# A change to a kernel

A Trainium2 kernel in raw Bass. Each change is traced through the code before it is run; then its result is given, and at the end why.

## The inputs

From the reference program:

~~~python
kernel_name = 'mk_gnn_resnorm_d4_gnn_r32_01cf53'
~~~

The reference program's inputs, by name, type and shape:

~~~text
x: float32 [1024, 512]
src: int32 [32768]
dst: int32 [32768]
edge_attr_8: float32 [32768, 8]
L0_gnn_Wq: float32 [512, 512]
L0_gnn_bq: float32 [512]
L0_gnn_Wk: float32 [512, 512]
L0_gnn_bk: float32 [512]
L0_gnn_Wv: float32 [512, 512]
L0_gnn_bv: float32 [512]
L0_gnn_Wo: float32 [512, 512]
L0_gnn_bo: float32 [512]
L0_gnn_ln1_g: float32 [512]
L0_gnn_ln1_b: float32 [512]
L0_gnn_ln2_g: float32 [512]
L0_gnn_ln2_b: float32 [512]
L0_gnn_W1: float32 [512, 1024]
L0_gnn_b1: float32 [1024]
L0_gnn_W2: float32 [1024, 512]
L0_gnn_b2: float32 [512]
L1_gnn_w_self: float32 [512, 512]
L1_gnn_w_neigh: float32 [512, 512]
L1_gnn_bias: float32 [512]
L1_gnn_gamma: float32 [512]
L1_gnn_beta: float32 [512]
L2_gnn_W_l: float32 [512, 512]
L2_gnn_b_l: float32 [512]
L2_gnn_W_r: float32 [512, 512]
L2_gnn_gamma: float32 [512]
L2_gnn_beta: float32 [512]
L3_gnn_W_self: float32 [512, 512]
L3_gnn_W_neigh: float32 [512, 512]
L3_gnn_bias: float32 [512]
L3_gnn_gamma: float32 [512]
L3_gnn_beta: float32 [512]
~~~

## The kernel

This version passes the check below. Parts that the changes do not touch are left out, as marked.

~~~python
import concourse.bass as bass
from concourse import mybir
from contextlib import ExitStack
N = 1024
C = 512
E = 32768
H = 8
D = C // H
HID = 1024
P = 128
NB = N // P
KC = C // P
HC = HID // P
HALF = 512
EPP = E // P
GT = 4
GE = GT * P
NG = 72
NT = NG * GT
RW = 2 + H
EPS = 1e-5
NEG = -1.0e30
NBANK = 8
DVE_TILES = 2
def gnn(nc, x, src, dst, edge_attr_8, Wq, bq, Wk, bk, Wv, bv, Wo, bo, ln1_g, ln1_b, ln2_g, ln2_b,
# ... lines 26 to 31 left out
    ALU = mybir.AluOpType
    ACT = mybir.ActivationFunctionType
    AX = mybir.AxisListType
    with ExitStack() as ctx:
        def sb(name, shape, dt=f32):
            return ctx.enter_context(nc.sbuf_tensor(name, shape, dt))
        def sem(name):
            return ctx.enter_context(nc.semaphore(name))
        X = sb("X", [P, NB, C])
        HR = sb("HR", [P, NB, C])
        TR = sb("TR", [P, KC, N])
        W = sb("W", [P, 16, C])
        KV = sb("KV", [P, 8192])
        CT = sb("CT", [P, NB, N])
        recs = sb("recs", [P, NT, RW])
        PR = sb("PR", [P, 2048])
        PV = sb("PV", [P, EPP * RW])
        VEC = sb("VEC", [P, 8, C])
# ... lines 50 to 53 left out
        ident = sb("ident", [P, P])
        ident_b = sb("ident_b", [P, P], bf16)
        ones = sb("ones", [P, P])
        bcol = sb("bcol", [P, 2 * KC + HC])
        bq8 = sb("bq8", [P, KC])
        dst_i = sb("dst_i", [P, NT], i32)
        row_i = sb("row_i", [P, EPP], i32)
        small = sb("small", [P, 16, 8])
# ... lines 62 to 82 left out
        prob = sb("prob", [P, 2, GT, H])
        Lacc = sb("Lacc", [P, NB, H])
        Z = KV[:, 0:4096].rearrange("p (b c) -> p b c", b=NB)
        QT = KV[:, 4096:6144].bitcast(bf16).rearrange("p (k n) -> p k n", k=KC)
        KTr = KV[:, 6144:8192].bitcast(bf16).rearrange("p (k n) -> p k n", k=KC)
        kvr = KV[:, :].rearrange("p (g j w) -> p g j w", g=2, j=GT)
        hidT = KV[:, :].rearrange("p (k n) -> p k n", k=HC)
        XT = KV[:, 0:4096].rearrange("p (k n) -> p k n", k=KC)
        SQ = KV[:, 4096:8192].rearrange("p (b c) -> p b c", b=NB)
# ... lines 92 to 99 left out
        kvst = PR[:, :].rearrange("p (s w) -> p s w", s=2)
# ... lines 101 to 106 left out
        pv = [PV[:, 0:2048].rearrange("p (j c) -> p j c", j=GT), W[:, 0:4, :]]
        Qs = W[:, 4:16, :].rearrange("p s c -> p (s c)").bitcast(bf16).rearrange(
            "p (s b c) -> p s b c", s=3, b=NB)
        tmpq = recs[:, 0:205, :].rearrange("p t r -> p (t r)")
# ... lines 111 to 119 left out
        ps = ctx.enter_context(nc.psum_tensor("ps", [P, NBANK, C], f32))
# ... lines 121 to 124 left out
        def kv_count(g, a):
            return g * 8 + (16 - 8 * a)
        ld_edges, ld_x, ld_vec, ld_w = sem("ld_edges"), sem("ld_x"), sem("ld_vec"), sem("ld_w")
        group_in = [sem("group_in0"), sem("group_in1")]
        filler_made, filler_stored, order_made = sem("filler_made"), sem("filler_stored"), sem("order_made")
        consts, dve_consts, attr_put = sem("consts"), sem("dve_consts"), sem("attr_put")
        dve_chain = sem("dve_chain")
# ... lines 132 to 138 left out
        tile_full, dve_drained, act_drained = sem("tile_full"), sem("dve_drained"), sem("act_drained")
        q_split = sem("q_split")
        kv_stored = [sem("kv_stored0"), sem("kv_stored1")]
        wt_loaded, wt_stored = [sem("wt_loaded0"), sem("wt_loaded1")], [sem("wt_stored0"), sem("wt_stored1")]
# ... lines 143 to 154 left out
        q_ps, c_ps, prod_done = sem("q_ps"), sem("c_ps"), sem("prod_done")
# ... lines 156 to 160 left out
        ld_vec2, ld_vec3, ld_vec4 = sem("ld_vec2"), sem("ld_vec3"), sem("ld_vec4")
        onorm, z2_rows, x_rows, mean_drained = sem("onorm"), sem("z2_rows"), sem("x_rows"), sem("mean_drained")
        centred, squared, bn_var, bn_std = sem("centred"), sem("squared"), sem("bn_var"), sem("bn_std")
        x_biased = sem("x_biased")
        rc_made, degree_put, bn_sums = sem("rc_made"), sem("degree_put"), sem("bn_sums")
        stored = sem("stored")
        order = []
        first = {}
        def part(name, count, engine):
            first[name] = len(order)
            order.extend([engine] * count)
        part("WT0", 12, "act")
        part("zT", 8, "act")
        part("WT12", 4, "act")
        part("K", 8, "dve")
        part("V", 8, "dve")
        part("WT16", 8, "act")
        part("KT", 8, "act")
        part("QT", 8, "act")
        part("order", 1, "dve")
        part("Q", 8, "dve")
        part("oT", 8, "act")
        part("wo", 8, "dve")
        for half in range(2):
# ... lines 185 to 197 left out
        def wt_tile(m):
            start = 0 if m < 12 else 12 if m < 16 else 16
            return first[f"WT{start}"] + m - start
        def h_tile(layer, b):
            return first["h2_rest"] + b - 1 if layer == 2 and b else first[f"h{layer}"] + b
        def drains(n):
            return order[:n + 1].count(order[n])
        def drained(n):
            return {"act": act_drained, "dve": dve_drained, "mean": mean_drained}[order[n]]
        def ln_sizes(which):
            return {"out2": [(0, 2), (2, 4), (4, 6), (6, 8)], "out3": [(0, 2), (2, 4), (4, 6), (6, 7), (7, 8)]}.get(
                which, [(0, NB // 2), (NB // 2, NB)])
        block = ctx.enter_context(nc.Block())
        @block.sync
        def _(sp):
# ... lines 213 to 216 left out
            def load_natural(m):
                w = (l1_ws, l1_wn, l2_wr, l2_wl, l3_ws, l3_wn)[m]
                sp.dma_start(wnat[m % 2], w.rearrange("(k p) c -> p k c", p=P)).then_inc(wt_loaded[m % 2], 16)
# ... lines 220 to 223 left out
                         recs[:, :, :].rearrange("p t r -> p (t r)")).then_inc(filler_stored, 16)
            for s, v in enumerate((ln1_g, ln1_b, bk, bv, bq)):
                sp.dma_start(VEC[:, s, :], v.rearrange("(o c) -> o c", o=1).to_broadcast([P, C])).then_inc(ld_vec, 16)
            for at, v, k in ((0, bq, KC), (KC, bk, KC), (2 * KC, b1, HC)):
                sp.dma_start(bcol[:, at:at + k], v.rearrange("(k p) -> p k", p=P),
                             allow_slow_non_contiguous=True).then_inc(ld_vec, 16)
            for s, w in ((4, Wk), (8, Wv), (0, Wq)):
                sp.dma_start(W[:, s:s + 4, :], w.rearrange("(k p) c -> p k c", p=P)).then_inc(ld_w, 16)
            def store_transposed(m):
                sp.wait_ge(act_drained, drains(wt_tile(4 * m + 3)))
                sp.dma_start(weights_t[m].rearrange("(k p) c -> p k c", p=P), wtr[m % 2]).then_inc(wt_stored[m % 2], 16)
            for m in range(4):
                store_transposed(m)
                load_natural(m + 2)
            for b in range(NB):
                sp.wait_ge(dve_drained, drains(first["K"] + 2 * b + 1))
                sp.dma_start(kv_table[b * P:(b + 1) * P, :], kvst[:, b % 2, :]).then_inc(kv_stored[b % 2], 16)
            store_transposed(4)
            store_transposed(5)
            sp.wait_ge(q_split, NB)
            sp.wait_ge(dve_drained, drains(first["order"]))
            def load_group(k, a, wait=True):
                g = sp.value_load(order_i[0:1, bass.ds(k, 1)], min_val=0, max_val=NG - 1)
                if wait:
                    sp.wait_ge(group_in[a], (k - a) * 8)
                sp.dma_start(recs[:, bass.ds(g * GT, GT), :],
                             records.rearrange("(p t) r -> p t r", p=P)[:, bass.ds(g * GT, GT), :]).then_inc(group_in[a], 16)
            def scattered(n):
                for a in range(2):
                    sp.wait_ge(scat[a], n * (16 * 8))
# ... lines 254 to 278 left out
            def load_wt(layer, slots):
                for m, s in enumerate(slots):
                    sp.dma_start(W[:, s:s + 4, :], weights_t[2 * (layer - 1) + m].rearrange(
                        "(k p) c -> p k c", p=P)).then_inc(ld_l[layer - 1], 16)
# ... lines 283 to 300 left out
        def _(pool):
# ... lines 302 to 313 left out
            def scatter_tiles(t0, a, k):
                nc.gpsimd.tensor_copy(stage_rec[:, a, :, :], rec_src[:, bass.ds(t0, 8), :]).then_inc(staged, 1)
                nc.gpsimd.tensor_copy(stage_row[:, a, :], row_i[:, bass.ds(t0, 8)]).then_inc(staged, 1)
                pool.wait_ge(staged, k)
                pool.sem_inc(pool_go, 1)
                for j in range(8):
                    nc.gpsimd.indirect_dma_start(
                        out=records[:, :], out_offset=bass.IndirectOffsetOnAxis(ap=stage_row[:, a, j:j + 1], axis=0),
                        in_=stage_rec[:, a, j, :], in_offset=None).then_inc(scat[a], 16)
# ... lines 323 to 334 left out
            def gather(g, a, k, wait=True):
                if wait:
                    for j in range(GT):
                        pool.wait_ge(kv_in[a][j], (g - a) * 8)
                nc.gpsimd.tensor_copy(idx[:, a, :], dst_i[:, bass.ds(g * GT, GT)]).then_inc(idx_ready, 1)
                pool.wait_ge(idx_ready, k)
                pool.sem_inc(pool_go, 1)
                for j in range(GT):
                    if wait and j == 0:
                        pool.wait_ge(pv_made, g - 1)
                        pool.sem_inc(pool_go, 1)
                    if wait and j >= DVE_TILES:
                        pool.wait_ge(act_pv_made, (g - 2) * (GT - DVE_TILES) + (j - DVE_TILES + 1))
                        pool.sem_inc(pool_go, 1)
                    nc.gpsimd.indirect_dma_start(
                        out=kvr[:, a, j, :], out_offset=None, in_=kv_table[:, :],
                        in_offset=bass.IndirectOffsetOnAxis(ap=idx[:, a, j:j + 1], axis=0)).then_inc(kv_in[a][j], 16)
            for a in range(2):
                pool.wait_ge(kv_stored[a], 16 * NB // 2)
            pool.wait_ge(recs_int, 1)
            pool.wait_ge(tile_full, first["zT"] + 8)
            gather(0, 0, 1, wait=False)
            pool.wait_ge(smm, NB * H)
            gather(1, 1, 2, wait=False)
            with pool.Fori(2, NG - 1, 2) as g:
                for a in range(2):
                    gather(g + a, a, g + (a + 1))
            pool.wait_ge(rc_made, 1)
            for b in range(NB):
                last = nc.gpsimd.tensor_tensor(CT[:, b, :], CT[:, b, :], inv_degree[:, :], ALU.mult)
            last.then_inc(cn_ready, 1)
            pool.wait_ge(ld_vec4, 32)
            pool.wait_ge(tile_full, h_tile(3, 0) + 1)
            for b in range(NB):
                nc.gpsimd.tensor_tensor(X[:, b, :], X[:, b, :], VEC[:, 2, :], ALU.add).then_inc(x_biased, 1)
        @block.scalar
        def _(act):
# ... lines 372 to 374 left out
            def root(lo, hi):
                roots[0] += 1
                act.wait_ge(ln_var, roots[0])
                nc.scalar.activation(std[:, lo:hi], var_e[:, lo:hi], ACT.Sqrt).then_inc(ln_std, 1)
            def drain(n, dest, func=None, **kw):
                act.wait_ge(tile_full, n + 1)
                if func is None:
                    nc.scalar.copy(dest, ps[:, n % NBANK, :]).then_inc(act_drained, 1)
                else:
                    nc.scalar.activation(dest, ps[:, n % NBANK, :], func, **kw).then_inc(act_drained, 1)
            def drain_T(name, dest):
                for m in range(2 * KC):
                    half, k = m // KC, m % KC
                    drain(first[name] + m, dest[:, k, half * HALF:(half + 1) * HALF])
            def drain_weights(lo, hi):
                for m in range(lo, hi):
                    if m >= 8 and m % 4 == 0:
                        act.wait_ge(wt_stored[m // 4 % 2], 16 * (m // 8))
                    drain(wt_tile(m), wtr[m // 4 % 2][:, m % 4, :])
            drain_weights(0, 8)
            root(0, NB // 2)
            drain_weights(8, 12)
            root(NB // 2, NB)
            drain_T("zT", TR)
            drain_weights(12, 24)
            for a in range(2):
                act.wait_ge(wt_stored[a], 48)
            act.wait_ge(ld_vec, 128)
            for name, dest, b0, scale in (("KT", KTr, bcol[:, KC:2 * KC], 1.0), ("QT", QT, bq8, float(D) ** -0.5)):
                if name == "QT":
                    act.wait_ge(dve_consts, 2)
                for m in range(2 * KC):
                    half, k = m // KC, m % KC
                    drain(first[name] + m, dest[:, k, half * HALF:(half + 1) * HALF], ACT.Identity,
                          bias=b0[:, k:k + 1], scale=scale)
            def distances(g, done, used, at=None):
                if used is not None:
                    act.wait_ge(used, g)
                tiles = recs[:, bass.ds((g if at is None else at) * GT, GT), :]
                for j in range(GT):
                    last = nc.scalar.activation(dist[:, j, :], iota_c[:, 0:P], ACT.Abs, bias=tiles[:, j, 0:1], scale=1.0)
                last.then_inc(done, 1)
                act.wait_ge(done, g + 1)
            act.wait_ge(dve_drained, drains(first["Q"] + NB - 1))
            def count_sources(g, a, wait=True, late=True):
                at = act.value_load(order_i[0:1, bass.ds(g, 1)], min_val=0, max_val=NG - 1)
                act.wait_ge(group_in[a], kv_count(g, a))
                distances(g, csrc_dist, csrc_oh if late else None, at)
                if wait:
                    act.wait_ge(cmm, g - 1)
                nc.scalar.activation(oh_b[:, a, :, :], dist[:, :, :], ACT.Relu, bias=1.0, scale=-1.0).then_inc(csrc_oh, 1)
            count_sources(0, 0, wait=False, late=False)
            count_sources(1, 1, wait=False)
            with act.Fori(2, NG - 1, 2) as g:
                for a in range(2):
                    count_sources(g + a, a)
            def edge_sources(g, a, wait=True, head=False):
                distances(g, src_dist, None if head else oh_made)
                if wait:
                    act.wait_ge(ohf_made, g - 1)
                nc.scalar.activation(oh_b[:, a, :, :], dist[:, :, :], ACT.Relu, bias=1.0, scale=-1.0).then_inc(oh_made, 1)
            def sources_f(g, a, wait=True):
                if wait:
                    act.wait_ge(agg_done, g - 1)
                nc.scalar.copy(oh_f[:, a, :, :], oh_b[:, a, :, :]).then_inc(ohf_made, 1)
            def onehots(g, a):
                act.wait_ge(ohT_ps, g + 1)
                nc.scalar.copy(ohT[:, a, :, :], psb[:, 0:GE].rearrange("p (j n) -> p j n", j=GT)).then_inc(ohT_sb, 1)
            def exps(g, a):
                act.wait_ge(z_made, g + 1)
                nc.scalar.activation(prob[:, a, :, :].rearrange("p j h -> p (j h)"), zsc[:, a, :],
                                     ACT.Exp).then_inc(p_made, 1)
            def act_values(g, a):
                act.wait_ge(p_made, g + 1)
                for j in range(DVE_TILES, GT):
                    for h in range(H):
                        last = nc.scalar.activation(pv[a][:, j, h * D:(h + 1) * D], kvr[:, a, j, C + h * D:C + (h + 1) * D],
                                                    ACT.Copy, scale=prob[:, a, j, h:h + 1])
                    last.then_inc(act_pv_made, 1)
            act.wait_ge(cmm, NG)
            act.wait_ge(csrc_oh, NG)
            edge_sources(0, 0, wait=False, head=True)
            edge_sources(1, 1, wait=False)
            onehots(0, 0)
            def edge_step(g, a, wait=True, copies=True, sources=True):
                if copies:
                    onehots(g + 1, 1 - a)
                sources_f(g, a, wait)
                if sources:
                    edge_sources(g + 2, a)
                exps(g, a)
                act_values(g, a)
# ... lines 467 to 476 left out
            for half in range(2):
# ... lines 478 to 480 left out
                if half == 0:
                    root(NB // 2, NB)
                for k in range(HC):
                    drain(first[f"hidT{half}"] + k, hidT[:, k, cols], ACT.Silu, bias=bcol[:, 2 * KC + k:2 * KC + k + 1])
            for lo, hi in ln_sizes("out"):
                root(lo, hi)
            for layer in (1, 2, 3):
# ... lines 488 to 502 left out
        def _(dve):
            chain = [0]
            def link(ins):
                chain[0] += 1
                ins.then_inc(dve_chain, 1)
                dve.wait_ge(dve_chain, chain[0])
# ... lines 509 to 561 left out
            def ln_stats(source, lo, hi):
                for b in range(lo, hi):
                    last = vec.bn_stats(stats[:, b, :], source[:, b, :])
                link(last)
                for b in range(lo, hi):
                    last = vec.bn_aggr(mv[:, b, :], stats[:, b, :])
                link(last)
                roots[0] += 1
                vec.tensor_scalar(var_e[:, lo:hi], mv[:, lo:hi, 1:2].rearrange("p b o -> p (b o)"), EPS, None,
                                  ALU.add).then_inc(ln_var, 1)
                dve.wait_ge(ln_std, roots[0])
                link(vec.reciprocal(rstd[:, lo:hi], std[:, lo:hi]))
            def ln_apply(dest, source, b):
                return vec.tensor_scalar(dest[:, b, :], source[:, b, :], mv[:, b, 0:1], rstd[:, b:b + 1],
                                         ALU.subtract, ALU.mult)
            def phased(lo, hi, *steps):
                for step in steps[:-1]:
                    for b in range(lo, hi):
                        last = step(b)
                    link(last)
                return steps[-1]
            dve.wait_ge(ld_x, 16)
            dve.wait_ge(ld_vec, 128)
            vec.tensor_scalar(bq8[:, :], bcol[:, 0:KC], float(D) ** -0.5, None, ALU.mult).then_inc(dve_consts, 1)
            for lo, hi in ln_sizes("ln1"):
                ln_stats(X, lo, hi)
                last_step = phased(lo, hi,
# ... lines 589 to 596 left out
                link(vec.scalar_tensor_tensor(gblk[:, :], iota_g[:, :], end8[:, b:b + 1], gblk[:, :],
                                              ALU.is_ge, ALU.add))
            vec.tensor_copy(gblk_i[:, :], gblk[:, :]).then_inc(gtab, 1)
            for b in range(NB):
                dve.wait_ge(tile_full, first["K"] + 2 * b + 1)
                if b >= 2:
                    dve.wait_ge(kv_stored[b % 2], 16 * (b // 2))
                vec.tensor_tensor(kvst[:, b % 2, 0:C], ps[:, (first["K"] + 2 * b) % NBANK, :], VEC[:, 2, :],
                                  ALU.add).then_inc(dve_drained, 1)
                dve.wait_ge(tile_full, first["K"] + 2 * b + 2)
                vec.tensor_tensor(kvst[:, b % 2, C:2 * C], ps[:, (first["K"] + 2 * b + 1) % NBANK, :], VEC[:, 3, :],
                                  ALU.add).then_inc(dve_drained, 1)
            dve.wait_ge(attr_put, 1)
            full, step_f = ctf[:, 0:2048], ctf[:, 2048:4096]
            full_bt = full.rearrange("p (b t) -> p b t", b=NB)
# ... lines 612 to 650 left out
                if b < NB - 2:
                    link(last)
            last.then_inc(order_made, 1)
            link(vec.memset(CT[:, :, :], 0.0))
            n = first["order"]
            dve.wait_ge(tile_full, n + 1)
            vec.tensor_copy(order_i[:, :], ps[0:1, n % NBANK, 0:2 * NG]).then_inc(dve_drained, 1)
            dve.wait_ge(filler_stored, 16)
            for b in range(NB):
                n = first["Q"] + b
                q0, q1 = tmpq[:, 0:C], tmpq[:, C:2 * C]
                dve.wait_ge(tile_full, n + 1)
                chain[0] += 1
                vec.tensor_tensor(q0, ps[:, n % NBANK, :], VEC[:, 4, :], ALU.add).then_inc(dve_drained, 1)
                dve.wait_ge(dve_drained, drains(n))
                chain[0] -= 1
                link(vec.tensor_scalar(q0, q0, float(D) ** -0.5, None, ALU.mult))
                link(vec.tensor_copy(Qs[:, 0, b, :], q0))
                link(vec.tensor_tensor(q1, q0, Qs[:, 0, b, :], ALU.subtract))
                link(vec.tensor_copy(Qs[:, 1, b, :], q1))
                link(vec.tensor_tensor(q0, q1, Qs[:, 1, b, :], ALU.subtract))
                chain[0] += 1
                vec.tensor_copy(Qs[:, 2, b, :], q0).then_inc(dve_chain, 1)
                dve.wait_ge(dve_chain, chain[0])
                dve.sem_inc(q_split, 1)
            dve.wait_ge(gtab, 1)
            for a in range(2):
                dve.wait_ge(kv_stored[a], 16 * NB // 2)
            def count_onehots(g, a, wait=True):
                if wait:
                    dve.wait_ge(cmm, g - 1)
                at = dve.value_load(order_i[0:1, bass.ds(g, 1)], min_val=0, max_val=NG - 1)
                dve.wait_ge(group_in[a], kv_count(g, a))
                tiles = recs[:, bass.ds(at * GT, GT), :]
                for j in range(GT):
                    last = vec.tensor_scalar(ohd[a][:, j, :], iota_c[:, :], tiles[:, j, 1:2], None, ALU.is_equal)
                last.then_inc(coh, 1)
            def count_flush(g, a, wait=True):
                at = dve.value_load(order_i[0:1, bass.ds(g + NG, 1)], min_val=0, max_val=NB - 1)
                dve.wait_ge(cmm, g + 1)
                if wait:
                    dve.wait_ge(cflush, g)
                vec.tensor_tensor(CT[:, at, :], CT[:, at, :],
                                  ps[:, 2 * a:2 * a + 2, :].rearrange("p a c -> p (a c)"), ALU.add).then_inc(cflush, 1)
# ... lines 695 to 728 left out
            def edge_scores(g, a, wait=True):
                for half in range(2):
# ... lines 731 to 733 left out
                    if wait and half == 0:
                        dve.wait_ge(summed, g)
                    vec.tensor_tensor(prod[:, 2 * half:2 * half + 2, :], ps[:, 2 * half:2 * half + 2, :],
                                      kvr[:, a, 2 * half:2 * half + 2, 0:C], ALU.mult).then_inc(prod_done, 1)
                dve.wait_ge(prod_done, g * 2 + 2)
                vec.tensor_reduce(score[:, a, :], prod_h, AX.X, ALU.add).then_inc(summed, 1)
                dve.wait_ge(summed, g + 1)
# ... lines 741 to 745 left out
                dve.wait_ge(c_ps, g + 1)
                vec.tensor_tensor(zsc[:, a, :], score[:, a, :], shift_ps, ALU.subtract).then_inc(z_made, 1)
            def block_of(g):
                return dve.value_load(gblk_i[0:1, bass.ds(g, 1)], min_val=0, max_val=NB - 1)
            def edge_flush(g, a, at, wait=True):
                dve.wait_ge(agg_done, g + 1)
                if wait:
                    dve.wait_ge(flushed, g)
                    dve.wait_ge(l_flushed, g)
                vec.tensor_tensor(Lacc[:, at, :], Lacc[:, at, :], psum_ps, ALU.add).then_inc(l_flushed, 1)
                vec.tensor_tensor(HR[:, at, :], HR[:, at, :], sums_ps, ALU.add).then_inc(flushed, 1)
            def edge_values(g, a):
                dve.wait_ge(p_made, g + 1)
                n = DVE_TILES
                vec.tensor_tensor(pv[a][:, 0:n, :].rearrange("p j (h d) -> p j h d", d=D),
                                  kvr[:, a, 0:n, C:2 * C].rearrange("p j (h d) -> p j h d", d=D),
                                  prob[:, a, 0:n, :].unsqueeze(3).to_broadcast([P, n, H, D]), ALU.mult).then_inc(pv_made, 1)
            dve.wait_ge(acc_zero, 2)
            at = block_of(0)
# ... lines 765 to 767 left out
            edge_values(1, 1)
            edge_flush(0, 0, at, wait=False)
            with dve.Fori(2, NG - 1, 2) as g:
                for a in range(2):
# ... lines 772 to 820 left out
            def gain_relu_add(v_g, v_b, relu, pre):
                steps = list(pre)
                steps.append(lambda b: vec.tensor_tensor(HR[:, b, :], HR[:, b, :], v_g, ALU.mult))
                if v_b is not None:
                    steps.append(lambda b: vec.tensor_tensor(HR[:, b, :], HR[:, b, :], v_b, ALU.add))
                if relu:
                    steps.append(lambda b: vec.scalar_tensor_tensor(HR[:, b, :], HR[:, b, :], 0.0, X[:, b, :],
                                                                    ALU.max, ALU.add))
                else:
                    steps.append(lambda b: vec.tensor_tensor(HR[:, b, :], HR[:, b, :], X[:, b, :], ALU.add))
                return steps
            def whole(lo, hi, steps):
                for step in steps:
                    for b in range(lo, hi):
                        last = step(b)
                    link(last)
            def take_h(layer, lo, hi, v_bias):
                for b in range(lo, hi):
                    n = h_tile(layer, b)
                    dve.wait_ge(tile_full, n + 1)
                    vec.tensor_tensor(HR[:, b, :], ps[:, n % NBANK, :], v_bias, ALU.add).then_inc(dve_drained, 1)
                dve.wait_ge(dve_drained, drains(h_tile(layer, hi - 1)))
            def finish(lo, hi):
                ln_stats(HR, lo, hi)
                for b in range(lo, hi):
                    ln_apply(X, HR, b).then_inc(x_rows, 1)
            def ln_layer(layer, v_bias, v_g, v_b, relu):
                for lo, hi in ln_sizes(f"out{layer}"):
                    take_h(layer, lo, hi, v_bias)
                    ln_stats(HR, lo, hi)
                    if layer == 3:
                        dve.wait_ge(x_biased, hi)
                    whole(lo, hi, gain_relu_add(v_g, v_b, relu, [lambda b: ln_apply(HR, HR, b)]))
                    finish(lo, hi)
# ... lines 855 to 878 left out
        def _(pe):
            mm = nc.tensor.matmul
            def free_bank(n):
                if n >= NBANK:
                    pe.wait_ge(drained(n - NBANK), drains(n - NBANK))
                return ps[:, n % NBANK, :]
            def transposes_half(n0, source, rows, count):
                pe.wait_ge(rows, count)
                for k in range(KC):
                    bank = free_bank(n0 + k)
                    for j in range(4):
                        last = nc.tensor.transpose(bank[:, j * P:(j + 1) * P], source[:, j, k * P:(k + 1) * P],
                                                   ident[:, :])
                    last.then_inc(tile_full, 1)
            def transposes(name, source, rows, per):
                for half in range(2):
                    transposes_half(first[name] + half * KC, source[:, 4 * half:4 * half + 4, :], rows,
                                    per + (half + 1) * (NB // 2))
# ... lines 897 to 905 left out
            def weight_transposes(lo, hi):
                for m in range(lo, hi):
                    pe.wait_ge(wt_loaded[m // 4 % 2], 16 * (m // 8 + 1))
                    bank = free_bank(wt_tile(m))
                    for j in range(4):
                        last = nc.tensor.transpose(bank[:, j * P:(j + 1) * P],
                                                   wnat[m // 4 % 2][:, j, (m % 4) * P:(m % 4 + 1) * P], ident[:, :])
                    last.then_inc(tile_full, 1)
            weight_transposes(0, 12)
            transposes("zT", Z, z_rows, 0)
            weight_transposes(12, 16)
            pe.wait_ge(ld_w, 48)
            for b in range(NB):
                for v in range(2):
                    n = first["K"] + 2 * b + v
                    pe.wait_ge(act_drained, drains(first["zT"] + KC * (b // 4) + KC - 1))
                    bank = free_bank(n)
                    for k in range(KC):
                        last = mm(bank, TR[:, k, b * P:(b + 1) * P], W[:, 4 + 4 * v + k, :],
                                  start=k == 0, stop=k == KC - 1)
                    last.then_inc(tile_full, 1)
            weight_transposes(16, 24)
            for name, w0 in (("KT", 4), ("QT", 0)):
                for m in range(2 * KC):
                    half, o = m // KC, m % KC
                    n = first[name] + m
                    bank = free_bank(n)
                    for k in range(KC):
                        last = mm(bank, W[:, w0 + k, o * P:(o + 1) * P], TR[:, k, half * HALF:(half + 1) * HALF],
                                  start=k == 0, stop=k == KC - 1)
                    last.then_inc(tile_full, 1)
            pe.wait_ge(order_made, 1)
            bank = free_bank(first["order"])
            for i, column in enumerate((small[:, 11, 0:1], small[:, 13, 0:1])):
                last = mm(bank[0:1, i * NG:(i + 1) * NG], column, ident[:, 0:NG], start=True, stop=True)
            last.then_inc(tile_full, 1)
            for b in range(NB):
                n = first["Q"] + b
                bank = free_bank(n)
                for k in range(KC):
                    last = mm(bank, TR[:, k, b * P:(b + 1) * P], W[:, k, :], start=k == 0, stop=k == KC - 1)
                last.then_inc(tile_full, 1)
            pe.wait_ge(act_drained, drains(first["QT"] + 7))
            pe.wait_ge(dve_drained, drains(first["Q"] + NB - 1))
            def count_mm(g, a, wait=True):
                pe.wait_ge(coh, g + 1)
                pe.wait_ge(csrc_oh, g + 1)
                if wait:
                    pe.wait_ge(cflush, g - 1)
                for j in range(GT):
                    for half in range(2):
                        last = mm(ps[:, 2 * a + half, :], oh_b[:, a, j, :], ohd[a][:, j, half * HALF:(half + 1) * HALF],
                                  start=j == 0, stop=j == GT - 1)
                last.then_inc(cmm, 1)
# ... lines 960 to 983 left out
            def edge_transposes(g, a, wait=True):
                pe.wait_ge(oh_made, g + 1)
                if wait:
                    pe.wait_ge(ohT_sb, g)
                for j in range(GT):
                    last = nc.tensor.transpose(psb[:, j * P:(j + 1) * P], oh_b[:, a, j, :], ident_b[:, :])
                last.then_inc(ohT_ps, 1)
# ... lines 991 to 1018 left out
            def block_of(g):
                return pe.value_load(gblk_i[0:1, bass.ds(g, 1)], min_val=0, max_val=NB - 1)
# ... lines 1021 to 1085 left out
                def mean_step(b):
                    pe.wait_ge(dve_drained, drains(h_tile(2, b)))
                    last = mm(free_bank(first["bn_mean"]), ones[:, :], HR[:, b, :], start=b == 0, stop=b == NB - 1)
                    if b == NB - 1:
                        last.then_inc(bn_sums, 1)
# ... lines 1091 to 1108 left out
_INS = ['x', 'src', 'dst', 'edge_attr_8', 'L0_gnn_Wq', 'L0_gnn_bq', 'L0_gnn_Wk', 'L0_gnn_bk', 'L0_gnn_Wv', 'L0_gnn_bv',
# ... lines 1110 to 1113 left out
def kernel(**inputs):
# ... lines 1115 to 1121 left out
    for name in _INS:
        a = _np.ascontiguousarray(inputs[name])
        arrays[f"in_{name}"] = a
        args.append(nc.dram_tensor(f"in_{name}", a.shape, _mybir.dt.from_np(a.dtype), kind="ExternalInput").ap())
    args.append(nc.dram_tensor("kv_table", (N, 2 * C), f32).ap())
    args.append(nc.dram_tensor("records", (P * NT, RW), f32).ap())
    args.append(nc.dram_tensor("weights_t", (6, C, C), f32).ap())
    args.append(nc.dram_tensor("out", (N, C), f32, kind="ExternalOutput").ap())
# ... lines 1130 to 1133 left out
~~~

## The check

Each version is built for the chip and then run in the instruction-level simulator with its race detector on. The run must end, and the outputs must be finite and agree with the reference within bounds. A version can fail by a data race, a semaphore race, a deadlock, NaN or inf, wrong values, a read of memory that it has not written, or a refusal by the build. The simulator fills memory that was never written with NaN and refuses most reads of bytes that still belong to an earlier tile. The race detector takes semaphore waits and drains, with what follows from them, as order. Queue order serves between TensorE's matmuls and transposes, except in the row-tile case below; on another engine it does not order a compute instruction's write after an earlier compute instruction's read, whatever the distance. It also counts as data races, when nothing orders them, two engines on one PSUM bank and 32-partition quadrant, reads included; two matmuls from different row tiles of one tiling mode into one bank and quadrant; and two Pool instructions in which different Q7 cores both read or both write the same 16 partitions, the cores being counted from each operand's start partition. A wait on an engine's compute instruction covers its earlier compute instructions. Most reads of SBUF or PSUM bytes last written under another tensor's name are refused, padding included.

## Change 1, to the kernel above

~~~diff
--- before.py
+++ after.py
@@ -54,8 +54,7 @@
         ident = sb("ident", [P, P])
         ident_b = sb("ident_b", [P, P], bf16)
         ones = sb("ones", [P, P])
-        bcol = sb("bcol", [P, 2 * KC + HC])
-        bq8 = sb("bq8", [P, KC])
+        b1_col = sb("b1_col", [P, HC])
         dst_i = sb("dst_i", [P, NT], i32)
         row_i = sb("row_i", [P, EPP], i32)
         small = sb("small", [P, 16, 8])
@@ -83,9 +82,9 @@
         prob = sb("prob", [P, 2, GT, H])
         Lacc = sb("Lacc", [P, NB, H])
         Z = KV[:, 0:4096].rearrange("p (b c) -> p b c", b=NB)
-        QT = KV[:, 4096:6144].bitcast(bf16).rearrange("p (k n) -> p k n", k=KC)
-        KTr = KV[:, 6144:8192].bitcast(bf16).rearrange("p (k n) -> p k n", k=KC)
-        kvr = KV[:, :].rearrange("p (g j w) -> p g j w", g=2, j=GT)
+        QT = KV[:, 0:2048].bitcast(bf16).rearrange("p (k n) -> p k n", k=KC)
+        KTr = KV[:, 2048:4096].bitcast(bf16).rearrange("p (k n) -> p k n", k=KC)
+        kvr = [KV[:, 4096:8192].rearrange("p (j w) -> p j w", j=GT), KV[:, 0:4096].rearrange("p (j w) -> p j w", j=GT)]
         hidT = KV[:, :].rearrange("p (k n) -> p k n", k=HC)
         XT = KV[:, 0:4096].rearrange("p (k n) -> p k n", k=KC)
         SQ = KV[:, 4096:8192].rearrange("p (b c) -> p b c", b=NB)
@@ -161,7 +160,7 @@
         ld_vec2, ld_vec3, ld_vec4 = sem("ld_vec2"), sem("ld_vec3"), sem("ld_vec4")
         onorm, z2_rows, x_rows, mean_drained = sem("onorm"), sem("z2_rows"), sem("x_rows"), sem("mean_drained")
         centred, squared, bn_var, bn_std = sem("centred"), sem("squared"), sem("bn_var"), sem("bn_std")
-        x_biased = sem("x_biased")
+        x_biased, q_scaled = sem("x_biased"), sem("q_scaled")
         rc_made, degree_put, bn_sums = sem("rc_made"), sem("degree_put"), sem("bn_sums")
         stored = sem("stored")
         order = []
@@ -172,13 +171,19 @@
         part("WT0", 12, "act")
         part("zT", 8, "act")
         part("WT12", 4, "act")
-        part("K", 8, "dve")
-        part("V", 8, "dve")
+        for b in range(NB + 1):
+            if b < NB:
+                part(f"K{b}", 1, "dve")
+                part(f"V{b}", 1, "dve")
+            if b:
+                part(f"KT{b - 1}", 1, "act")
         part("WT16", 8, "act")
-        part("KT", 8, "act")
-        part("QT", 8, "act")
         part("order", 1, "dve")
-        part("Q", 8, "dve")
+        for b in range(NB + 1):
+            if b < NB:
+                part(f"Q{b}", 1, "dve")
+            if b:
+                part(f"QT{b - 1}", 1, "act")
         part("oT", 8, "act")
         part("wo", 8, "dve")
         for half in range(2):
@@ -224,9 +229,7 @@
                          recs[:, :, :].rearrange("p t r -> p (t r)")).then_inc(filler_stored, 16)
             for s, v in enumerate((ln1_g, ln1_b, bk, bv, bq)):
                 sp.dma_start(VEC[:, s, :], v.rearrange("(o c) -> o c", o=1).to_broadcast([P, C])).then_inc(ld_vec, 16)
-            for at, v, k in ((0, bq, KC), (KC, bk, KC), (2 * KC, b1, HC)):
-                sp.dma_start(bcol[:, at:at + k], v.rearrange("(k p) -> p k", p=P),
-                             allow_slow_non_contiguous=True).then_inc(ld_vec, 16)
+            sp.dma_start(b1_col[:, :], b1.rearrange("(k p) -> p k", p=P), allow_slow_non_contiguous=True).then_inc(ld_vec, 16)
             for s, w in ((4, Wk), (8, Wv), (0, Wq)):
                 sp.dma_start(W[:, s:s + 4, :], w.rearrange("(k p) c -> p k c", p=P)).then_inc(ld_w, 16)
             def store_transposed(m):
@@ -236,11 +239,12 @@
                 store_transposed(m)
                 load_natural(m + 2)
             for b in range(NB):
-                sp.wait_ge(dve_drained, drains(first["K"] + 2 * b + 1))
+                sp.wait_ge(dve_drained, drains(first[f"V{b}"]))
                 sp.dma_start(kv_table[b * P:(b + 1) * P, :], kvst[:, b % 2, :]).then_inc(kv_stored[b % 2], 16)
             store_transposed(4)
             store_transposed(5)
             sp.wait_ge(q_split, NB)
+            sp.wait_ge(tile_full, first[f"QT{NB - 1}"] + 1)
             sp.wait_ge(dve_drained, drains(first["order"]))
             def load_group(k, a, wait=True):
                 g = sp.value_load(order_i[0:1, bass.ds(k, 1)], min_val=0, max_val=NG - 1)
@@ -347,12 +351,11 @@
                         pool.wait_ge(act_pv_made, (g - 2) * (GT - DVE_TILES) + (j - DVE_TILES + 1))
                         pool.sem_inc(pool_go, 1)
                     nc.gpsimd.indirect_dma_start(
-                        out=kvr[:, a, j, :], out_offset=None, in_=kv_table[:, :],
+                        out=kvr[a][:, j, :], out_offset=None, in_=kv_table[:, :],
                         in_offset=bass.IndirectOffsetOnAxis(ap=idx[:, a, j:j + 1], axis=0)).then_inc(kv_in[a][j], 16)
             for a in range(2):
                 pool.wait_ge(kv_stored[a], 16 * NB // 2)
             pool.wait_ge(recs_int, 1)
-            pool.wait_ge(tile_full, first["zT"] + 8)
             gather(0, 0, 1, wait=False)
             pool.wait_ge(smm, NB * H)
             gather(1, 1, 2, wait=False)
@@ -396,17 +399,16 @@
             drain_weights(8, 12)
             root(NB // 2, NB)
             drain_T("zT", TR)
-            drain_weights(12, 24)
-            for a in range(2):
-                act.wait_ge(wt_stored[a], 48)
-            act.wait_ge(ld_vec, 128)
-            for name, dest, b0, scale in (("KT", KTr, bcol[:, KC:2 * KC], 1.0), ("QT", QT, bq8, float(D) ** -0.5)):
-                if name == "QT":
-                    act.wait_ge(dve_consts, 2)
-                for m in range(2 * KC):
-                    half, k = m // KC, m % KC
-                    drain(first[name] + m, dest[:, k, half * HALF:(half + 1) * HALF], ACT.Identity,
-                          bias=b0[:, k:k + 1], scale=scale)
+            drain_weights(12, 16)
+            def drain_block_T(name, dest):
+                for b in range(NB):
+                    n = first[f"{name}{b}"]
+                    act.wait_ge(tile_full, n + 1)
+                    nc.scalar.copy(dest[:, :, b * P:(b + 1) * P],
+                                   ps[:, n % NBANK, :].rearrange("p (k n) -> p k n", k=KC)).then_inc(act_drained, 1)
+            drain_block_T("KT", KTr)
+            drain_weights(16, 24)
+            drain_block_T("QT", QT)
             def distances(g, done, used, at=None):
                 if used is not None:
                     act.wait_ge(used, g)
@@ -415,7 +417,7 @@
                     last = nc.scalar.activation(dist[:, j, :], iota_c[:, 0:P], ACT.Abs, bias=tiles[:, j, 0:1], scale=1.0)
                 last.then_inc(done, 1)
                 act.wait_ge(done, g + 1)
-            act.wait_ge(dve_drained, drains(first["Q"] + NB - 1))
+            act.wait_ge(dve_drained, drains(first[f"Q{NB - 1}"]))
             def count_sources(g, a, wait=True, late=True):
                 at = act.value_load(order_i[0:1, bass.ds(g, 1)], min_val=0, max_val=NG - 1)
                 act.wait_ge(group_in[a], kv_count(g, a))
@@ -448,7 +450,7 @@
                 act.wait_ge(p_made, g + 1)
                 for j in range(DVE_TILES, GT):
                     for h in range(H):
-                        last = nc.scalar.activation(pv[a][:, j, h * D:(h + 1) * D], kvr[:, a, j, C + h * D:C + (h + 1) * D],
+                        last = nc.scalar.activation(pv[a][:, j, h * D:(h + 1) * D], kvr[a][:, j, C + h * D:C + (h + 1) * D],
                                                     ACT.Copy, scale=prob[:, a, j, h:h + 1])
                     last.then_inc(act_pv_made, 1)
             act.wait_ge(cmm, NG)
@@ -481,7 +483,7 @@
                 if half == 0:
                     root(NB // 2, NB)
                 for k in range(HC):
-                    drain(first[f"hidT{half}"] + k, hidT[:, k, cols], ACT.Silu, bias=bcol[:, 2 * KC + k:2 * KC + k + 1])
+                    drain(first[f"hidT{half}"] + k, hidT[:, k, cols], ACT.Silu, bias=b1_col[:, k:k + 1])
             for lo, hi in ln_sizes("out"):
                 root(lo, hi)
             for layer in (1, 2, 3):
@@ -581,8 +583,7 @@
                     link(last)
                 return steps[-1]
             dve.wait_ge(ld_x, 16)
-            dve.wait_ge(ld_vec, 128)
-            vec.tensor_scalar(bq8[:, :], bcol[:, 0:KC], float(D) ** -0.5, None, ALU.mult).then_inc(dve_consts, 1)
+            dve.wait_ge(ld_vec, 96)
             for lo, hi in ln_sizes("ln1"):
                 ln_stats(X, lo, hi)
                 last_step = phased(lo, hi,
@@ -597,15 +598,6 @@
                 link(vec.scalar_tensor_tensor(gblk[:, :], iota_g[:, :], end8[:, b:b + 1], gblk[:, :],
                                               ALU.is_ge, ALU.add))
             vec.tensor_copy(gblk_i[:, :], gblk[:, :]).then_inc(gtab, 1)
-            for b in range(NB):
-                dve.wait_ge(tile_full, first["K"] + 2 * b + 1)
-                if b >= 2:
-                    dve.wait_ge(kv_stored[b % 2], 16 * (b // 2))
-                vec.tensor_tensor(kvst[:, b % 2, 0:C], ps[:, (first["K"] + 2 * b) % NBANK, :], VEC[:, 2, :],
-                                  ALU.add).then_inc(dve_drained, 1)
-                dve.wait_ge(tile_full, first["K"] + 2 * b + 2)
-                vec.tensor_tensor(kvst[:, b % 2, C:2 * C], ps[:, (first["K"] + 2 * b + 1) % NBANK, :], VEC[:, 3, :],
-                                  ALU.add).then_inc(dve_drained, 1)
             dve.wait_ge(attr_put, 1)
             full, step_f = ctf[:, 0:2048], ctf[:, 2048:4096]
             full_bt = full.rearrange("p (b t) -> p b t", b=NB)
@@ -651,27 +643,35 @@
                 if b < NB - 2:
                     link(last)
             last.then_inc(order_made, 1)
+            for b in range(NB):
+                if b >= 2:
+                    dve.wait_ge(kv_stored[b % 2], 16 * (b // 2))
+                    dve.wait_ge(tile_full, first[f"KT{b - 2}"] + 1)
+                for v, name in enumerate("KV"):
+                    n = first[f"{name}{b}"]
+                    dve.wait_ge(tile_full, n + 1)
+                    vec.tensor_tensor(kvst[:, b % 2, v * C:(v + 1) * C], ps[:, n % NBANK, :], VEC[:, 2 + v, :],
+                                      ALU.add).then_inc(dve_drained, 1)
             link(vec.memset(CT[:, :, :], 0.0))
             n = first["order"]
             dve.wait_ge(tile_full, n + 1)
             vec.tensor_copy(order_i[:, :], ps[0:1, n % NBANK, 0:2 * NG]).then_inc(dve_drained, 1)
             dve.wait_ge(filler_stored, 16)
             for b in range(NB):
-                n = first["Q"] + b
-                q0, q1 = tmpq[:, 0:C], tmpq[:, C:2 * C]
+                n = first[f"Q{b}"]
+                q, rest1, rest2 = (tmpq[:, i * C:(i + 1) * C] for i in (b % 2, 2, 3))
+                if b >= 2:
+                    dve.wait_ge(tile_full, first[f"QT{b - 2}"] + 1)
                 dve.wait_ge(tile_full, n + 1)
-                chain[0] += 1
-                vec.tensor_tensor(q0, ps[:, n % NBANK, :], VEC[:, 4, :], ALU.add).then_inc(dve_drained, 1)
+                vec.tensor_tensor(q, ps[:, n % NBANK, :], VEC[:, 4, :], ALU.add).then_inc(dve_drained, 1)
                 dve.wait_ge(dve_drained, drains(n))
-                chain[0] -= 1
-                link(vec.tensor_scalar(q0, q0, float(D) ** -0.5, None, ALU.mult))
-                link(vec.tensor_copy(Qs[:, 0, b, :], q0))
-                link(vec.tensor_tensor(q1, q0, Qs[:, 0, b, :], ALU.subtract))
-                link(vec.tensor_copy(Qs[:, 1, b, :], q1))
-                link(vec.tensor_tensor(q0, q1, Qs[:, 1, b, :], ALU.subtract))
-                chain[0] += 1
-                vec.tensor_copy(Qs[:, 2, b, :], q0).then_inc(dve_chain, 1)
-                dve.wait_ge(dve_chain, chain[0])
+                vec.tensor_scalar(q, q, float(D) ** -0.5, None, ALU.mult).then_inc(q_scaled, 1)
+                dve.wait_ge(q_scaled, b + 1)
+                link(vec.tensor_copy(Qs[:, 0, b, :], q))
+                link(vec.tensor_tensor(rest1, q, Qs[:, 0, b, :], ALU.subtract))
+                link(vec.tensor_copy(Qs[:, 1, b, :], rest1))
+                link(vec.tensor_tensor(rest2, rest1, Qs[:, 1, b, :], ALU.subtract))
+                link(vec.tensor_copy(Qs[:, 2, b, :], rest2))
                 dve.sem_inc(q_split, 1)
             dve.wait_ge(gtab, 1)
             for a in range(2):
@@ -734,7 +734,7 @@
                     if wait and half == 0:
                         dve.wait_ge(summed, g)
                     vec.tensor_tensor(prod[:, 2 * half:2 * half + 2, :], ps[:, 2 * half:2 * half + 2, :],
-                                      kvr[:, a, 2 * half:2 * half + 2, 0:C], ALU.mult).then_inc(prod_done, 1)
+                                      kvr[a][:, 2 * half:2 * half + 2, 0:C], ALU.mult).then_inc(prod_done, 1)
                 dve.wait_ge(prod_done, g * 2 + 2)
                 vec.tensor_reduce(score[:, a, :], prod_h, AX.X, ALU.add).then_inc(summed, 1)
                 dve.wait_ge(summed, g + 1)
@@ -758,7 +758,7 @@
                 dve.wait_ge(p_made, g + 1)
                 n = DVE_TILES
                 vec.tensor_tensor(pv[a][:, 0:n, :].rearrange("p j (h d) -> p j h d", d=D),
-                                  kvr[:, a, 0:n, C:2 * C].rearrange("p j (h d) -> p j h d", d=D),
+                                  kvr[a][:, 0:n, C:2 * C].rearrange("p j (h d) -> p j h d", d=D),
                                   prob[:, a, 0:n, :].unsqueeze(3).to_broadcast([P, n, H, D]), ALU.mult).then_inc(pv_made, 1)
             dve.wait_ge(acc_zero, 2)
             at = block_of(0)
@@ -915,38 +915,39 @@
             transposes("zT", Z, z_rows, 0)
             weight_transposes(12, 16)
             pe.wait_ge(ld_w, 48)
-            for b in range(NB):
-                for v in range(2):
-                    n = first["K"] + 2 * b + v
+            def block_transpose(n, rows):
+                bank = free_bank(n)
+                for k in range(KC):
+                    last = nc.tensor.transpose(bank[:, k * P:(k + 1) * P], rows[:, k * P:(k + 1) * P], ident[:, :])
+                last.then_inc(tile_full, 1)
+            for b in range(NB + 1):
+                if b < NB:
                     pe.wait_ge(act_drained, drains(first["zT"] + KC * (b // 4) + KC - 1))
-                    bank = free_bank(n)
-                    for k in range(KC):
-                        last = mm(bank, TR[:, k, b * P:(b + 1) * P], W[:, 4 + 4 * v + k, :],
-                                  start=k == 0, stop=k == KC - 1)
-                    last.then_inc(tile_full, 1)
+                    for name, w0 in (("K", 4), ("V", 8)):
+                        bank = free_bank(first[f"{name}{b}"])
+                        for k in range(KC):
+                            last = mm(bank, TR[:, k, b * P:(b + 1) * P], W[:, w0 + k, :], start=k == 0, stop=k == KC - 1)
+                        last.then_inc(tile_full, 1)
+                if b:
+                    pe.wait_ge(dve_drained, drains(first[f"K{b - 1}"]))
+                    block_transpose(first[f"KT{b - 1}"], kvst[:, (b - 1) % 2, 0:C])
             weight_transposes(16, 24)
-            for name, w0 in (("KT", 4), ("QT", 0)):
-                for m in range(2 * KC):
-                    half, o = m // KC, m % KC
-                    n = first[name] + m
-                    bank = free_bank(n)
-                    for k in range(KC):
-                        last = mm(bank, W[:, w0 + k, o * P:(o + 1) * P], TR[:, k, half * HALF:(half + 1) * HALF],
-                                  start=k == 0, stop=k == KC - 1)
-                    last.then_inc(tile_full, 1)
             pe.wait_ge(order_made, 1)
             bank = free_bank(first["order"])
             for i, column in enumerate((small[:, 11, 0:1], small[:, 13, 0:1])):
                 last = mm(bank[0:1, i * NG:(i + 1) * NG], column, ident[:, 0:NG], start=True, stop=True)
             last.then_inc(tile_full, 1)
-            for b in range(NB):
-                n = first["Q"] + b
-                bank = free_bank(n)
-                for k in range(KC):
-                    last = mm(bank, TR[:, k, b * P:(b + 1) * P], W[:, k, :], start=k == 0, stop=k == KC - 1)
-                last.then_inc(tile_full, 1)
-            pe.wait_ge(act_drained, drains(first["QT"] + 7))
-            pe.wait_ge(dve_drained, drains(first["Q"] + NB - 1))
+            for b in range(NB + 1):
+                if b < NB:
+                    bank = free_bank(first[f"Q{b}"])
+                    for k in range(KC):
+                        last = mm(bank, TR[:, k, b * P:(b + 1) * P], W[:, k, :], start=k == 0, stop=k == KC - 1)
+                    last.then_inc(tile_full, 1)
+                if b:
+                    pe.wait_ge(q_scaled, b)
+                    block_transpose(first[f"QT{b - 1}"], tmpq[:, (b - 1) % 2 * C:((b - 1) % 2 + 1) * C])
+            pe.wait_ge(act_drained, drains(first[f"QT{NB - 1}"]))
+            pe.wait_ge(dve_drained, drains(first[f"Q{NB - 1}"]))
             def count_mm(g, a, wait=True):
                 pe.wait_ge(coh, g + 1)
                 pe.wait_ge(csrc_oh, g + 1)
~~~

### Trace

1. Hunks in order.
- `bcol` and `bq8` go; `b1_col` [P, HC] comes.
- `QT` moves to KV columns 0:2048 and `KTr` to 2048:4096. `kvr[0]` is now 4096:8192 and `kvr[1]` is 0:4096, so the halves swap.
- `q_scaled` is new.
- The tile order becomes K0 V0 K1 V1 KT0 ... K7 V7 KT6 KT7, WT16, order, Q0 Q1 QT0 ... Q7 QT6 QT7.
- SP: six `ld_vec` loads, a new index for the kv stores, and a wait for QT7 before group loads.
- Pool: `kvr[a]`, and the zT wait is removed.
- ACT: KT and QT are block copies; WT16 drains sit between them. The waits `wt_stored[a], 48`, `ld_vec, 128` and `dve_consts, 2` go.
- DVE: the K/V drains move behind `order_made`; `tmpq` is used as four rows; the scaled q is signalled.
- PE: KT and QT become transposes of `kvst` and `tmpq` rows.

2. Tile counting. PE trip b=0 fills K0, V0; b=1 fills K1, V1, KT0; b=8 fills KT7. The list has the same sequence. ACT drains WT12, KT0-7, WT16, QT0-7, the order of "act" entries. DVE drains K0, V0, ..., V7, order, Q0-7, the order of "dve" entries. `free_bank` waits for tile n-8 by its own engine's count, so each bank is released before reuse.

3. Does the K/V pipeline deadlock? At b=2 DVE waits for `kv_stored[0]` 16 and KT0 full. KT0 needs K0 drained, which DVE did at b=0, and K1, V1 issued before it, which need only free banks. At b=7 it waits for `kv_stored[1]` 48 and KT5; that tile follows V6 on PE, and V6 needs only its bank freed. DVE now finishes the order table first, and nothing printed there needs K or V. `store_transposed(4)` follows the kv stores; ACT tile m=16 waits for `wt_stored[0]` 32, from stores 0 and 2, issued before them. The chain moves.

4. `kvst` slots. PE reads `kvst[:, (b-1)%2, 0:C]` after `dve_drained` reaches K(b-1). DVE rewrites the slot only after `first[f"KT{b - 2}"] + 1`, and the store by its wait. Both readers are closed.

5. `tmpq` holds 205*10 = 2050 floats; rows 0..3 use 2048. Row b%2 is rewritten after QT(b-2) is full; `rest1` and `rest2` are rewritten after the `link` of their readers. PE waits for `q_scaled` b before QT(b-1). DVE waits for `filler_stored` 16 before row 0. SP's record loads overwrite `recs` only after `q_split` 8 and QT7 full, so the PE read is covered.

6. `Qs` covers W slots 4:16, formerly Wk and Wv. DVE writes it after Q0 is full, later on PE than every K and V matmul. Q reads W 0:4 only. Disjoint.

7. Operands. Four fp32 128x128 transposes fill one 2 KiB bank; output dtype is fp32. ACT reads that bank as [P, 4, 128] and writes bf16 to SBUF, legal. Column k of the block lands at `dest[:, k, b*P:...]`, the former layout. Bias is already in K, and q is scaled before the signal, so the values keep their meaning.

8. Constants. Six DMAs give 96, equal to the DVE wait. ACT reads `b1_col` much later; it follows DVE tiles that follow that wait. Whether `dve_consts` or `ld_vec` is awaited at an old total elsewhere is in lines left out.

9. `KTr` and `QT` now overwrite Z. ACT waits for KT0 full, behind all zT transposes on PE, the last readers of Z. `gather(1, 1, ...)` overwrites this half after `smm, NB * H`, as `QT` and `KTr` need.

10. What did the removed `act.wait_ge(wt_stored[a], 48)` protect? It stood shortly before ACT's first write of `KTr` and `QT` to columns 4096:8192. The staging `wtr` has two slots of 4*512 floats, together 4096 floats, as many as that half holds. Its definition is in the lines left out, but a wait for the DMA readers of `wtr` on ACT there makes sense only if `KTr`/`QT` overlaid it. Moving them to the lower half agrees with dropping the wait.

11. Who writes the upper half next? `gather(0, 0, 1, wait=False)` into `kvr[0]`, now 4096:8192. Its printed waits are `kv_stored` 64 each, `recs_int` 1 and its own `idx_ready`. The kv stores precede `store_transposed(4)` and `(5)` on SP, so their completion says nothing of those two. `recs_int` plausibly follows the group loads, issued after stores 4 and 5; but the Trainium skill's DMA page says completion is not FIFO per issuing engine and that a DMA's completion semaphore is the order. `wt_stored` at 48 shows that stores 4 and 5 have finished reading `wtr`.

12. Is 48 awaited elsewhere? The printed ACT waits reach at most 16*(20//8) = 32. SP's printed part has none; lines 254 to 278 could hold one for `load_wt`, but that would not necessarily precede the gather. If none exists, `load_wt` reading `weights_t` also lacks its order after stores 4 and 5, since ACT's old wait was the visible link.

13. Correction to weight: the overlay of `wtr` is inferred, and `recs_int` has an unseen producer. A detector that lets a later SP DMA's completion cover earlier ones would also accept the gather. The finding is strong but not certain.

14. Weighing: pipeline, counts, layouts and legality hold. The one exposed place is the gather into the upper KV half against stores 4 and 5, whose completion no printed wait now observes. A data race is forecast; the main alternative is a pass through an unseen wait or a different place for `wtr`.

Verdict before the run: it fails with a data race (chance of passing: 42 in 100).

### Result

The version passed the check.

## Why change 1 passed

A near version failed with a data race:

~~~text
RaceCondition: Single-core race (core 0)
WRITE(recs) without proper synchronization with prior op READ(recs) which is PE instruction #293, but this WRITE is only synchronized with PE instructions through #290. The current op is SDMA packets on HWDGE queue of SP (qSPDynamicHW) engines 0,1,2,3,4,5,6,7,8,9,10,11,12,13,14,15 (#34 on engine 0).
Prior Instruction I-3663 :  PE Matmult out=[dt.float32@ps_set+3840:[[4096, 128], [1, 128]]] in=[dt.float32@ident_set:[[128, 128], [1, 128]], dt.float32@recs_set+256:[[2880, 128], [1, 128]]] start_tensor_calc=True stop_tensor_calc=True is_transpose=True tile_size=(128, 128) tile_position=(0, 0) 
[cut]
~~~

From that version to this one:

~~~diff
--- before.py
+++ after.py
@@ -245,4 +245,5 @@
             store_transposed(5)
             sp.wait_ge(q_split, NB)
+            sp.wait_ge(tile_full, first[f"QT{NB - 1}"] + 1)
             sp.wait_ge(dve_drained, drains(first["order"]))
             def load_group(k, a, wait=True):
@@ -356,5 +357,4 @@
                 pool.wait_ge(kv_stored[a], 16 * NB // 2)
             pool.wait_ge(recs_int, 1)
-            pool.wait_ge(tile_full, first["zT"] + 8)
             gather(0, 0, 1, wait=False)
             pool.wait_ge(smm, NB * H)
~~~

The easiest place to break is `tmpq`, a view of `recs`. PE now reads it for the `QT` transposes, and SP's group loads later overwrite it.

`q_split` at `NB` shows only that DVE has finished. DVE itself waits for `first[f"QT{b - 2}"] + 1`, so at b=7 it has seen QT5 full. QT6 and QT7 remain. PE starts them after `q_scaled` and nothing on DVE's side waits for them.

The near version lacked `sp.wait_ge(tile_full, first[f"QT{NB - 1}"] + 1)` and raced on exactly this. Its message names a PE transpose reading `recs_set+256` into `ps_set+3840`. Counting tiles gives QT6 = 71, bank 7. Offset 3840 is column 256 of that bank, so k=2, and `recs` offset 256 is k=2 of row 0, the even row. The writer is an SDMA transfer on SP's queue, likely the first `load_group`.

In the passing version that wait covers QT7 and, PE completing matmuls in order, QT6. The deciding rule comes from the message: a write needs an order after an earlier read. The TensorE page adds that matmuls complete in program order.

On a chip. No chip run of this version is shown, and a pass in the simulator leaves that open.

The trace in hindsight. Step 5 visited the deciding place and closed it correctly: "SP's record loads overwrite `recs` only after `q_split` 8 and QT7 full". It did not note that `q_split` alone reaches only QT5, which makes the QT7 wait essential, and the last step did not count it as the riskiest access.

The forecast went wrong in steps 10 to 12. From the size of `wtr` and a removed `act.wait_ge(wt_stored[a], 48)` they inferred an overlay on KV columns 4096:8192. They then treated the absence of a printed 48 wait as absence of order before `gather(0, 0, 1, wait=False)`. Step 13 called the overlay an inference and named `recs_int` as a possible link, yet the verdict kept the race. The check's rule, "A wait on an engine's compute instruction covers its earlier compute instructions", does not say whether it extends to DMA completions, so it did not settle the point either way. The pass shows no such race in the simulator; which link orders it, or whether the overlay exists, is not settled by the printed lines. Step 12's further worry about `load_wt` was conditional on no such wait in the unprinted lines, and the pass does not bear it out. Step 6 is also loose in saying that slots 4:16 were "formerly Wk and Wv": those two weights filled only slots 4:12, and the printed lines do not show what used 12:16.

To carry over. When a change makes TensorE read a scratch view that a DMA later overwrites, check that the DMA's issuer waits for the last TensorE reader, and not only for the engine that wrote the scratch. Do not build a forecast on an inferred overlay.
